# A change to a kernel

A Trainium2 kernel in raw Bass. Each change is traced through the code before it is run; then its result is given, and at the end why.

## The inputs

From the reference program:

~~~python
kernel_name = 'mk_prb_d1_jaxref_r4_10bb3b'
~~~

The reference program's inputs, by name, type and shape:

~~~text
L0_attn_x: float32 [1, 4096, 256]
L0_attn_W_in: float32 [256, 768]
L0_attn_b_in: float32 [768]
L0_attn_k0: float32 [1, 256, 128]
L0_attn_k1: float32 [1, 256, 128]
L0_attn_gamma: float32 [256]
L0_attn_beta: float32 [256]
L0_attn_W_out: float32 [256, 256]
L0_attn_b_out: float32 [256]
L0_ffn_w_gate: int32 [768, 256]
L0_ffn_w_up: int32 [768, 256]
L0_ffn_w_down: int32 [256, 768]
~~~

## The kernel

This version passes the check below. Parts that the changes do not touch are left out, as marked.

~~~python
import math
from contextlib import ExitStack
import concourse.bass as bass
from concourse import mybir
P = 128
ALU = mybir.AluOpType
ACT = mybir.ActivationFunctionType
F32 = mybir.dt.float32
F16 = mybir.dt.float16
BF16 = mybir.dt.bfloat16
I32 = mybir.dt.int32
U32 = mybir.dt.uint32
AX = mybir.AxisListType
def hyena_ffn_kernel(nc, x, W_in, b_in, k0, k1, gamma, beta, W_out, b_out, w_gate, w_up, w_down, out):
    T, D = x.shape[1], x.shape[2]
    K = k0.shape[2]
    H = w_gate.shape[0]
    NB = T // P
    KD = D // P
    HB = H // P
    CG = 16
    CH = CG // 2
    NG = D // CG
    CR = 32
# ... lines 25 to 51 stand in the diff
        return min(b for b in range(LAST) if blocks_by(b, late, early) > p)
    V_AT = [step_of(p, V_LATE, V_EARLY) for p in range(NB)]
    X_AT = [step_of(p, X_LATE, X_EARLY) for p in range(NB)]
    PB = 8
    NPB = NB // PB
    CHUNK = 512
    TPC = CHUNK // P
# ... lines 59 to 65 stand in the diff
    PER_V = D * 2 * W
    EPS = 1e-5
    TINY = 1e-30
    EXPONENT = 0x7F800000
    XN_MAX = 16.0
    TOP = 2.0 ** 15
# ... lines 72 to 78 stand in the diff
    taps_seq = nc.dram_tensor("taps_seq", [2 * PER_V + K], F16, kind="Internal").ap()
    with ExitStack() as ctx:
        def sb(name, shape, dt=F32):
            return ctx.enter_context(nc.sbuf_tensor(name, shape, dt))
        def sem(name):
            return ctx.enter_context(nc.semaphore(name))
        def bank(name):
            return ctx.enter_context(nc.psum_tensor(name, [P, 512], F32))
        res = sb("res", [P, NB, D])
        xT = sb("xT", [P, 4, T], F16)
# ... lines 89 to 93 left out
        wgu = sb("wgu", [P, HB, 2, KD, 2 * P], F16)
        wd = sb("wd", [P, HB // 2, 2, 2, D], F16)
# ... lines 96 to 104 left out
        mv = sb("mv", [P, NB, 2])
        lns = sb("lns", [P, 8, NB])
        minus_half = sb("minus_half", [P, 8])
# ... lines 108 to 116 left out
        flag = sb("flag", [P, 1], I32)
        ymax = sb("ymax", [P, NG, NB])
        gb_row = dgm[0:2 * KD, :]
        r1, r2, r1p, nmr, ls0, r2r = (lns[:, i, :] for i in range(6))
# ... lines 121 to 123 left out
        st = lns[:, 4:7, :]
        at = {}
        def borrow(name, flat, n):
            at[name] = at.get(name, 0) + n
            assert at[name] <= flat.shape[1]
# ... lines 129 to 154 left out
        x_bank = [bank_g, bank_u, bank_d[1]]
        w_bank = bank_d[0]
        y_bank = [*bank_p, bank_g, bank_u]
        o_bank = [*bank_c, *bank_d]
        half = 3 * D // 2
        x_loaded = [sem(f"x_loaded{i}") for i in range(NBATCH)]
        win_loaded, gb_loaded, bin_loaded, bout_loaded = sem("win_loaded"), sem("gb_loaded"), sem("bin_loaded"), sem("bout_loaded")
        k_loaded, wout_loaded, int_loaded = sem("k_loaded"), sem("wout_loaded"), [sem(f"int_loaded{i}") for i in range(3)]
        consts_ready = sem("consts_ready")
        dve_chain, pool_chain = sem("dve_chain"), sem("pool_chain")
        gb_tp, gnorm_ready, wsq_ready, norm_mm = sem("gb_tp"), sem("gnorm_ready"), sem("wsq_ready"), sem("norm_mm")
        bbc_ready, beta_mm, bsq_ready = sem("bbc_ready"), sem("beta_mm"), sem("bsq_ready")
        scl_ready, wgs_ready, wqh_ready, wql_ready, bias_ready = (
            sem("scl_ready"), [sem(f"wgs_ready{k}") for k in range(2)], sem("wqh_ready"), [sem(f"wql_ready{k}") for k in range(2)],
# ... lines 169 to 176 stand in the diff
        pm_ready, pm_tp, rm_ready, max_mm = sem("pm_ready"), sem("pm_tp"), sem("rm_ready"), sem("max_mm")
        ffn_consts = sem("ffn_consts")
        flag_ready, sc_ready, unit_tp, unit_h, unit_l = sem("flag_ready"), sem("sc_ready"), sem("unit_tp"), sem("unit_h"), sem("unit_l")
        proj_mm, proj_ev, vx_ready, vh_ready, vl_ready = (
            sem("proj_mm"), sem("proj_ev"), sem("vx_ready"), sem("vh_ready"), sem("vl_ready"))
        res_ready, bout_added = sem("res_ready"), sem("bout_added")
        band_loaded = [[sem(f"band_loaded{v}{h}") for h in range(2)] for v in range(2)]
        conv_mm = [sem(f"conv_mm{i}") for i in range(2)]
        lo_copied, c_added, y1_ready, y1h_ready, y1l_ready, y2_ready = (
            sem("lo_copied"), sem("c_added"), sem("y1_ready"), sem("y1h_ready"), sem("y1l_ready"), sem("y2_ready"))
        gate_mm, up_mm, sg_ready, h_ready, hh_ready, hl_ready, down_mm, folded = (
            sem("gate_mm"), sem("up_mm"), sem("sg_ready"), sem("h_ready"), sem("hh_ready"), sem("hl_ready"),
            sem("down_mm"), sem("folded"))
        wo_max, wo_tp, wo_rm, wo_all, wo_ready = sem("wo_max"), sem("wo_tp"), sem("wo_rm"), sem("wo_all"), sem("wo_ready")
        st_ready, ysc_ready, y_tp, yh_ready, yl_ready, out_mm, out_ready = (
            sem("st_ready"), sem("ysc_ready"), sem("y_tp"), sem("yh_ready"), sem("yl_ready"), sem("out_mm"), sem("out_ready"))
        out_stored = sem("out_stored")
        def c(i, n=1):
            return cst[:, i:i + n]
        C_MAX, C_REC, C_POW, C_SC = 0, 3, 6, 9
        C_GS, C_HS, C_FS, C_T = 12, 13, 14, 15
        C_OP, C_OM, C_OS = 16, 17, 18
        def col(ap, i):
            return ap[:, i:i + 1]
        def pair_src(q):
            if q < HB:
                return gu_f[:, 2 * q:2 * q + 2, :], c(C_SC + q // (HB // 2))
# ... lines 204 to 216 stand in the diff
            return None if G >= NG - 2 else NPB * (G // 2 + 1) + 2 * (G % 2)
        block = ctx.enter_context(nc.Block())
        @block.sync
        def _(sp):
            def load_x(m):
                s = slice(CUTS[m], CUTS[m + 1])
                sp.dma_start(res[:, s, :], x_v[:, s, :]).then_inc(x_loaded[m], 16)
            load_x(0)
            sp.dma_start(win[:, :, :], W_in.rearrange("(k p) n -> p k n", p=P)).then_inc(win_loaded, 16)
            load_x(1)
# ... lines 227 to 242 left out
            for G in range(NG):
                for v in range(2):
                    for h in range(2):
# ... lines 246 to 249 left out
                        elif G > 0:
# ... lines 251 to 259 left out
        def _(pe):
# ... lines 261 to 263 left out
            pe.wait_ge(gb_loaded, 32)
            nc.tensor.transpose(w_bank[:, 0:2 * KD], gb_row[:, :], ident32[0:2 * KD, 0:2 * KD]).then_inc(gb_tp, 1)
            pe.wait_ge(wsq_ready, 2)
            for i in range(2):
                for k in range(KD):
                    last = mm(bank_c[i][:, 0:half], ones16, wsq[:, k, i * half:(i + 1) * half], k == 0, k == KD - 1)
            last.then_inc(norm_mm, 1)
            def transpose_x(b):
                pe.wait_ge(xn_ready[NORM[b]], nth(NORM, b, NORM[b]))
                if b >= 3:
# ... lines 274 to 281 stand in the diff
                last.then_inc(x_tp, 1)
            def x1_evicted(j):
                if X1[j] == "A":
                    pe.wait_ge(x1a_ready, nth(X1, j, "A"))
                else:
                    pe.wait_ge(x1v_ready, nth(X1, j, "V"))
            def project_x1(b):
                if REVERSE[b] == "A":
                    pe.wait_ge(xra_ready, nth(REVERSE, b, "A"))
                else:
# ... lines 292 to 299 left out
                        n += 1
                last.then_inc(x1_mm, 1)
            def project(n, b):
                r = n // NPB
                o = bank_p[n % 2][:, (b % PB) * 2 * CR:(b % PB + 1) * 2 * CR].rearrange("p (i c) -> p i c", i=2)
                i = 0
                for e, f in ((0, 0), (1, 0), (0, 1)):
                    for k in range(KD):
                        w = wq[:, f, k, :].rearrange("p (i c) -> p i c", i=3)[:, 0:3:2, r * CR:(r + 1) * CR]
                        last = mm(o, xT[:, 2 * e + k, b * P:(b + 1) * P], w, i == 0, i == 5)
# ... lines 310 to 321 stand in the diff
                    for r in range(2):
                        last = nc.tensor.transpose(pair_bank(q)[:, (2 * k + r) * P:(2 * k + r + 1) * P], src[:, r, k * P:(k + 1) * P], ident32[:, :])
                last.then_inc(unit_tp, 1)
            def beta_weights(part):
                i, k = divmod(part, 3)
                cols = slice(i * half, (i + 1) * half)
                if part == 0:
                    pe.wait_ge(bbc_ready, 1)
                    pe.wait_ge(bin_loaded, 16)
                    pe.wait_ge(sdg_ready, 1)
                if k == 0 and i > 0:
                    pe.wait_ge(bias_ready, i)
                if k < KD:
                    mm(w_bank[:, 0:half], bbc[:, k, :], win[:, k, cols], k == 0, False)
                else:
                    mm(w_bank[:, 0:half], ident32[:, :], bin_row[:, cols], False, True).then_inc(beta_mm, 1)
            def scale_columns():
                pe.wait_ge(scl_ready, 1)
                for i in range(6):
                    last = mm(w_bank[:, i:i + 1], scl[:, i * P:(i + 1) * P], ident32[:, 0:1], True, True)
                last.then_inc(sdg_mm, 1)
            def first_stage(b):
                if b < NB:
                    transpose_x(b)
                if b in BETA:
                    beta_weights(BETA.index(b))
                if b == SDG - 1:
                    scale_columns()
                if b == min(V_AT[0], X_AT[0]):
                    pe.wait_ge(wqh_ready, 2)
                    for k in range(KD):
                        pe.wait_ge(wql_ready[k], 1)
                for p in range(blocks_by(b - 1, V_LATE, V_EARLY), blocks_by(b, V_LATE, V_EARLY)):
                    if p % PB == 0 and p // PB >= 2:
                        pe.wait_ge(proj_ev, p // PB - 1)
                    if p > min(b, NB - 1) - 3:
                        pe.wait_ge(xl_ready, p + 1)
                    last = project(p // PB, p)
                    if p % PB == PB - 1:
                        last.then_inc(proj_mm, 1)
                for p in range(blocks_by(b - 1, X_LATE, X_EARLY), blocks_by(b, X_LATE, X_EARLY)):
                    project_x1(p)
                prepare(b)
            def prepare(slot):
                if slot == FLAG_PE[0]:
                    pe.wait_ge(pm_ready, 1)
                    pe.wait_ge(bias_ready, 2)
                    nc.tensor.transpose(w_bank[:, 0:P], pmw[:, :], ident32[:, :]).then_inc(pm_tp, 1)
                if slot == FLAG_PE[1]:
                    pe.wait_ge(rm_ready, 1)
                    mm(w_bank[:, 0:16], ones[:, :], dgm[:, 0:16], True, True).then_inc(max_mm, 1)
                for q in range(PAIRS):
                    if PAIR_PE[q] == slot:
                        transpose_pair(q)
            def ffn_part(n, i, general):
                if n < 0:
                    return
                h = n % HB
# ... lines 380 to 387 stand in the diff
                        pe.wait_ge(free, n)
                    steps = [(e, f, k) for e, f in terms for k in range(KD)]
                    per = len(steps) / 4
                    for j in range(int(i % 4 * per), int((i % 4 + 1) * per)):
                        e, f, k = steps[j]
                        last = mm(o[:, :], wgu[:, u // 2, f, k, (u % 2) * P:(u % 2 + 1) * P], xT[:, 2 * e + k, tok], j == 0, j == len(steps) - 1)
                    if i % 4 == 3:
                        last.then_inc(done, 1)
                elif n >= 2:
# ... lines 397 to 402 stand in the diff
                    if h == 0 and n > 0:
                        pe.wait_ge(folded, 2 * (n // HB))
                terms = [(0, 0), (1, 0)] + ([(0, 1)] if general else [])
                t = i // 2
                o = bank_d[t // 2][:, (t % 2) * D:(t % 2 + 1) * D]
                for j in ((0,) if i % 2 == 0 else range(1, len(terms))):
                    e, f = terms[j]
                    last = mm(o, hhl[:, n % 3, e, t * P:(t + 1) * P], wd[:, h // 2, f, h % 2, :], h == 0 and j == 0 and t % 2 == 0,
                              h == HB - 1 and j == len(terms) - 1)
                if i == 7:
                    last.then_inc(down_mm, 1)
            def ffn_step(n, general):
                for i in range(16):
                    ffn_part(n, i, general)
            def convolve_beside(G, v, n, general):
                for i in range(CG):
                    if v == 1 and i == CH:
                        prepare(LAST + 6 * G + 4)
                    conv_channel(G, v, i)
                    ffn_part(n, i, general)
            def convolve_ahead(G, v, n, general):
                for i in range(8):
                    conv_channel(G, v, 2 * i)
                    conv_channel(G, v, 2 * i + 1)
                    ffn_part(n, i, general)
                for i in range(8, 16):
                    ffn_part(n, i, general)
            def project_beside(G, n, general):
                banks = banks_of(G)
                for i in range(16):
                    if i == 8:
                        prepare(LAST + 6 * G + 2)
                    if banks is not None:
                        m = banks + i // PB
                        if i % PB == 0:
                            pe.wait_ge(proj_ev, m - 1)
                        last = project(m, PB * (m % NPB) + i % PB)
                        if i % PB == PB - 1:
                            last.then_inc(proj_mm, 1)
                    ffn_part(n, i, general)
            def conv_channel(G, v, i):
# ... lines 444 to 446 left out
                if v == 0 and i == 0:
                    if g == 0:
                        pe.wait_ge(vh_ready, NPB * (r + 1))
                        pe.wait_ge(vl_ready, NPB * (r + 1))
# ... lines 451 to 469 left out
            def find_wo_max():
                pe.wait_ge(proj_ev, NPB * NR - 1)
# ... lines 472 to 476 left out
            def first_half(G, general):
                n = SG * G - LATE
                if G == NG - 2:
                    find_wo_max()
                prepare(LAST + 6 * G)
                if G < NG - 2:
                    convolve_beside(G, 0, n, general)
                else:
                    convolve_ahead(G, 0, n, general)
                if G == NG - 2:
                    spread_wo_max()
                prepare(LAST + 6 * G + 1)
            def second_half(G, general):
                n = SG * G - LATE
                project_beside(G, n + 1, general)
                prepare(LAST + 6 * G + 3)
                if G < NG - 1:
                    convolve_beside(G, 1, n + 2, general)
                else:
# ... lines 496 to 503 stand in the diff
                    ffn_step(n, general)
                for i in range(8):
                    down_part(STEPS - 2, i, general)
                pe.wait_ge(wo_ready, 1)
                pe.wait_ge(y2_ready, 2 * NG)
                transpose_y(0)
                transpose_y(1)
                for i in range(8):
                    down_part(STEPS - 1, i, general)
# ... lines 513 to 523 left out
            def project_out(b):
                pe.wait_ge(yh_ready, b + 1)
                pe.wait_ge(yl_ready, b + 1)
                if b >= 4:
                    pe.wait_ge(out_ready, b - 3)
                elif b >= 2:
                    pe.wait_ge(folded, 2 * NCHUNK - 3 + b)
                o = o_bank[b % 4][:, 0:D]
                n = 0
                for e, f in ((0, 0), (1, 0), (0, 1)):
                    for k in range(KD):
# ... lines 535 to 546 stand in the diff
                body(False)
            with pe.Else():
                body(True)
        @block.scalar
        def _(act):
            for dst, src, s in (
                *((gb_row[i * KD:(i + 1) * KD, :], a.rearrange("(k p) -> k p", p=P), gb_loaded) for i, a in enumerate((gamma, beta))),
                (bin_row[:, :], bass.AP(b_in.tensor, b_in.offset, [[0, P], [1, 3 * D]]), bin_loaded),
            ):
                act.dma_start(dst, src).then_inc(s, 16)
            act.wait_ge(consts_ready, 1)
            nc.scalar.activation(cst[:, 20:21], minus_half[:, 0:1], ACT.Silu)
# ... lines 559 to 568 left out
            def normalise(b):
                act.wait_ge(r_ready, batch_of(b) + 1)
                if b >= 4:
                    act.wait_ge(x_tp, b - 3)
                nc.scalar.activation(xn[:, b % 4, :], res[:, b, :], ACT.Identity, bias=col(nmr, b), scale=col(r1, b)).then_inc(xn_ready["A"], 1)
            def round_x(b):
                act.wait_ge(x_tp, b + 1)
                nc.scalar.copy(xT[:, 0:KD, b * P:(b + 1) * P],
                               x_bank[b % 3][:, 0:D].rearrange("p (k t) -> p k t", k=KD)).then_inc(xh_ready, 1)
            def reverse_x(b):
                act.wait_ge(xl_ready, b + 1)
                if b >= 4:
                    act.wait_ge(x1_mm, b - 3)
                nc.scalar.copy(xr[:, b % 4, :, ::-1], xT[:, :, b * P:(b + 1) * P]).then_inc(xra_ready, 1)
# ... lines 583 to 589 stand in the diff
            def round_v(n):
                r, m = divmod(n, NPB)
                act.wait_ge(vx_ready, n + 1)
                nc.scalar.copy(vhl[:, r % 2, 0, :, PB * m:PB * (m + 1)], vx[:, r % 2, 0, :, PB * m:PB * (m + 1)]).then_inc(vh_ready, 1)
            def round_pair(q):
                if q == 0:
                    act.wait_ge(sc_ready, 1)
                act.wait_ge(unit_tp, q + 1)
                nc.scalar.activation(pair_dst(q, 0), pair_bank(q)[:, :].rearrange("p (k t) -> p k t", k=2), ACT.Copy,
                                     scale=pair_src(q)[1]).then_inc(unit_h, 1)
            def prepare(slot):
                for q in range(PAIRS):
                    if PAIR_A[q] == slot:
# ... lines 603 to 605 left out
            for b in range(LAST):
# ... lines 607 to 622 left out
                if b in ROUND_V:
                    round_v(ROUND_V.index(b))
# ... lines 625 to 644 left out
            def round_y1(G, h):
                chans = slice(h * CH, (h + 1) * CH)
# ... lines 647 to 654 left out
            for G in range(NG):
                n = SG * G - LATE
                prepare(LAST + 6 * G)
                if G < NG - 2:
# ... lines 659 to 664 left out
                prepare(LAST + 6 * G + 1)
                if G < NG - 2:
# ... lines 667 to 673 left out
                prepare(LAST + 6 * G + 2)
                ffn(n + 1, [silu, round_h])
                if banks_of(G) is not None:
                    round_v(banks_of(G))
                prepare(LAST + 6 * G + 3)
                if G < NG - 1:
# ... lines 680 to 684 left out
                if banks_of(G) is not None:
                    round_v(banks_of(G) + 1)
                prepare(LAST + 6 * G + 4)
                if G < NG - 1:
# ... lines 689 to 693 left out
                prepare(LAST + 6 * G + 5)
            for n in range(STEPS - LATE, STEPS - 1):
# ... lines 696 to 718 left out
        def _(dve):
            chain = [0]
            def link(ins):
                chain[0] += 1
                ins.then_inc(dve_chain, 1)
                dve.wait_ge(dve_chain, chain[0])
# ... lines 725 to 728 left out
                return nc.vector.tensor_scalar(dst, dst, scale, None, ALU.mult)
            def block_stats(first, last):
                for b in range(first, last):
                    if b in CUTS:
                        dve.wait_ge(x_loaded[batch_of(b)], 16)
                    ins = nc.vector.bn_stats(stats[:, b % 8, :], res[:, b, :])
                ins.then_inc(half_stats, 1)
            def aggregate(first, last, batches):
                dve.wait_ge(half_stats, batches)
                for b in range(first, last):
# ... lines 739 to 744 stand in the diff
                nc.vector.tensor_scalar(xn[:, b % 4, :], res[:, b, :], col(r1, b), col(nmr, b), ALU.mult, ALU.add).then_inc(xn_ready["V"], 1)
            def split_x(b):
# ... lines 747 to 759 stand in the diff
                                        ALU.mult).then_inc(x1v_ready, 1)
            def reverse_x(b):
                dve.wait_ge(xl_ready, b + 1)
                dve.wait_ge(x1_mm, b - 3)
                nc.vector.tensor_copy(xr[:, b % 4, :, ::-1], xT[:, :, b * P:(b + 1) * P]).then_inc(xrv_ready, 1)
# ... lines 765 to 770 stand in the diff
                                        bank_p[n % 2][:, :].rearrange("p (b c) -> p c b", b=PB), r2b, ALU.mult).then_inc(proj_ev, 1)
            def split_pair(q):
                dve.wait_ge(unit_h, q + 1)
                nc.vector.scalar_tensor_tensor(out=pair_dst(q, 1), in0=pair_bank(q)[:, :].rearrange("p (k t) -> p k t", k=2),
                                               scalar=pair_src(q)[1], in1=pair_dst(q, 0), op0=ALU.mult,
                                               op1=ALU.subtract).then_inc(unit_l, 1)
            def column_scales():
                dve.wait_ge(norm_mm, 1)
                dve.wait_ge(bsq_ready, 1)
                for i in range(2):
                    cols = slice(i * half, (i + 1) * half)
                    last = nc.vector.scalar_tensor_tensor(out=tsq[:, cols], in0=bank_c[i][:, 0:half], scalar=4.0 * D,
                                                          in1=tsq[:, cols], op0=ALU.mult, op1=ALU.add)
                link(last)
                link(nc.vector.tensor_scalar(scl.bitcast(I32), tsq.bitcast(I32), 1, EXPONENT, ALU.logical_shift_right, ALU.bitwise_and))
                nc.vector.tensor_scalar(scl.bitcast(I32), scl.bitcast(I32), -1.0, float(205 << 23), ALU.mult, ALU.add).then_inc(scl_ready, 1)
# ... lines 787 to 790 left out
            def integer_max(i):
# ... lines 792 to 794 left out
                ins = nc.vector.tensor_reduce(pmw[:, i:i + 1], src.rearrange("p r d -> p (r d)"), AX.X, ALU.max, apply_absolute_value=True)
                if i == 8:
                    ins.then_inc(pm_ready, 1)
# ... lines 798 to 800 left out
            def input_bias(i):
                dve.wait_ge(beta_mm, i + 1)
                cols = slice(i * half, (i + 1) * half)
                nc.vector.tensor_tensor(bias[:, cols], w_bank[:, 0:half], scl[:, cols], ALU.mult).then_inc(bias_ready, 1)
            def weight_flag():
                dve.wait_ge(max_mm, 1)
                link(nc.vector.tensor_reduce(c(C_MAX, 3), w_bank[:, 0:9].rearrange("p (i t) -> p i t", t=3), AX.X, ALU.max))
                link(nc.vector.tensor_reduce(c(C_T), c(C_MAX, 3), AX.X, ALU.max))
                nc.vector.tensor_scalar(flag[:, :], c(C_T), EXACT, None, ALU.is_gt).then_inc(flag_ready, 1)
# ... lines 810 to 825 left out
            def prepare(slot):
                for i in range(9):
                    if MAXIMA[i] == slot:
                        integer_max(i)
                if slot == FLAG_V[0]:
                    dve.wait_ge(pm_tp, 1)
                    link(nc.vector.tensor_reduce(c(C_T), w_bank[:, 0:P], AX.X, ALU.max))
                    nc.vector.tensor_scalar(dgm[:, 0:16], ident32[:, 0:16], c(C_T), None, ALU.mult).then_inc(rm_ready, 1)
                if slot == FLAG_V[1]:
                    weight_flag()
                    weight_scales()
                if slot == FLAG_V[2]:
                    hidden_scale()
                if slot == FLAG_V[3]:
                    fold_scale()
                for q in range(PAIRS):
                    if PAIR_V[q] == slot:
                        split_pair(q)
            dve.wait_ge(gb_tp, 1)
            link(nc.vector.tensor_copy(gb[:, :, :].rearrange("p i k -> p (i k)"), w_bank[:, 0:2 * KD]))
            link(nc.vector.scalar_tensor_tensor(out=gnorm[:, 0:2, :], in0=gb[:, :, :], scalar=-1.0, in1=gb[:, :, :], op0=ALU.mult, op1=ALU.max))
            nc.vector.tensor_tensor(gnorm[:, 2, :], gnorm[:, 0, :], gnorm[:, 1, :], ALU.min)
            link(nc.vector.tensor_tensor(gnorm[:, 3, :], gnorm[:, 0, :], gnorm[:, 1, :], ALU.max))
            nc.vector.scalar_tensor_tensor(out=gnorm[:, 0, :], in0=gnorm[:, 2, :], scalar=0.5, in1=gnorm[:, 3, :],
                                           op0=ALU.mult, op1=ALU.add).then_inc(gnorm_ready, 1)
            block_stats(0, 4)
            aggregate(0, 4, 1)
            block_stats(4, 8)
            aggregate(4, 8, 2)
            column_scales()
            done = [8]
# ... lines 857 to 862 stand in the diff
                    n = STATS[b - 1]
                    aggregate(done[0] - n, done[0], 2 + sum(1 for t in STATS if t < b))
                for p in range(NB):
                    if X_AT[p] - 1 == b and REVERSE[p] == "V":
                        reverse_x(p)
                for j in range(NB // 2):
                    if X_AT[2 * j + 1] + 1 == b and X1[j] == "V":
                        evict_x1(j)
# ... lines 871 to 876 stand in the diff
                if b == max(STATS):
                    aggregate(NB - STATS[b], NB, 2 + len(STATS))
                if b == WLO:
                    split_input_weights()
                if b in BIAS:
                    input_bias(BIAS.index(b))
                if b == SDG:
                    dve.wait_ge(sdg_mm, 1)
                    nc.vector.tensor_copy(sdg[:, :], w_bank[:, 0:6]).then_inc(sdg_ready, 1)
                if b == KMAX:
                    dve.wait_ge(k_loaded, 64)
# ... lines 888 to 893 stand in the diff
                dve.wait_ge(up_mm, n + 1)
                nc.vector.scalar_tensor_tensor(out=sgh[:, n % 2, :], in0=bank_u[:, :], scalar=c(C_HS), in1=sgh[:, n % 2, :],
                                               op0=ALU.mult, op1=ALU.mult).then_inc(h_ready, 1)
            def split_h(n):
                dve.wait_ge(hh_ready, n + 1)
                nc.vector.tensor_tensor(hhl[:, n % 3, 1, :], sgh[:, n % 2, :], hhl[:, n % 3, 0, :], ALU.subtract).then_inc(hl_ready, 1)
            def fold(chunk):
                dve.wait_ge(down_mm, HB * (chunk + 1))
                dve.wait_ge(bout_added, TPC * (chunk + 1))
                for a in range(2):
                    tiles = res[:, TPC * chunk + 2 * a:TPC * chunk + 2 * a + 2, :].rearrange("p b d -> p (b d)")
                    nc.vector.scalar_tensor_tensor(out=tiles, in0=bank_d[a][:, :], scalar=c(C_FS), in1=tiles,
                                                   op0=ALU.mult, op1=ALU.add).then_inc(folded, 1)
            def add_halves(G, v, h):
# ... lines 908 to 911 left out
                nc.vector.tensor_tensor(y1f[:, h * CH:(h + 1) * CH, :], o[:, 0, :, :], conv_lo[:, h, :, :], ALU.add).then_inc(c_added, 1)
            def split_y1(G, h):
                chans = slice(h * CH, (h + 1) * CH)
# ... lines 915 to 950 left out
            earlier = stats[:, :, :].rearrange("p n s -> p (n s)")[:, 0:NB]
            for G in range(NG):
                n = SG * G - LATE
                prepare(LAST + 6 * G)
                if G == NG - 2:
                    diagonal_of_maxima()
                if G == NG - 1:
                    link(token_max(G - 1))
                elif G > 0:
                    token_max(G - 1)
                add_halves(G, 0, 0)
                if G < NG - 2:
# ... lines 963 to 968 left out
                prepare(LAST + 6 * G + 1)
                if n in FOLD_AT:
                    fold(FOLD_AT.index(n))
                if G < NG - 2:
# ... lines 973 to 980 left out
                prepare(LAST + 6 * G + 2)
                if banks_of(G) is not None:
# ... lines 983 to 985 left out
                prepare(LAST + 6 * G + 3)
                if banks_of(G) is not None:
# ... lines 988 to 990 left out
                if G == NG - 8:
                    output_scales()
                if G == NG - 6:
                    output_weights()
                if G == NG - 4:
                    output_maxima()
                if G == NG - 2:
                    scale_output_weights()
                if G == NG - 1:
                    split_output_weights()
                    nc.vector.tensor_reduce(earlier, ymax[:, 0:NG - 1, :].rearrange("p g b -> p b g"), AX.X, ALU.max)
                prepare(LAST + 6 * G + 4)
                add_halves(G, 1, 0)
                if G < NG - 1:
# ... lines 1005 to 1011 left out
                prepare(LAST + 6 * G + 5)
            link(token_max(NG - 1))
            split_h(STEPS - LATE - 1)
            for n in range(STEPS - LATE, STEPS):
                hidden(n)
                if n == STEPS - LATE:
                    link(nc.vector.tensor_tensor(st[:, 2, :], earlier, ymax[:, NG - 1, :], ALU.max))
# ... lines 1019 to 1023 left out
                if n in FOLD_AT:
                    fold(FOLD_AT.index(n))
# ... lines 1026 to 1031 left out
            def finish(b):
                dve.wait_ge(out_mm, b + 1)
                o = o_bank[b % 4][:, 0:D]
                nc.vector.scalar_tensor_tensor(out=res[:, b, :], in0=o, scalar=col(st[:, 1, :], b), in1=res[:, b, :],
                                               op0=ALU.mult, op1=ALU.add).then_inc(out_ready, 1)
# ... lines 1037 to 1044 left out
        def _(pool):
            chain = [0]
            def link(ins):
                chain[0] += 1
                ins.then_inc(pool_chain, 1)
                pool.wait_ge(pool_chain, chain[0])
            nc.gpsimd.memset(minus_half[:, :], -0.5)
# ... lines 1052 to 1057 left out
                                         pattern=[[-1, P]], channel_multiplier=1))
            link(nc.gpsimd.affine_select(out=flip, in_=flip, compare_op=ALU.not_equal, fill=1.0, base=1 - P,
                                         pattern=[[1, P]], channel_multiplier=1))
            nc.gpsimd.memset(kpd[:, :, :, :, :].rearrange("p h v e w -> p (h v e w)").bitcast(F32), 0.0).then_inc(consts_ready, 1)
            def first_scales(m):
                pool.wait_ge(stats_ready, m + 1)
                s = slice(CUTS[m], CUTS[m + 1])
                mean, var = mv[:, s, 0], mv[:, s, 1]
                half_power = minus_half[:, 0:s.stop - s.start]
                link(nc.gpsimd.tensor_scalar(ls0[:, s], var, EPS, None, ALU.add))
# ... lines 1068 to 1081 stand in the diff
                nc.gpsimd.tensor_scalar(xn[:, b % 4, :], res[:, b, :], col(r1, b), col(nmr, b), ALU.mult, ALU.add).then_inc(xn_ready["P"], 1)
            def add_bias(n):
                r, m = divmod(n, NPB)
                if n == 0:
                    pool.wait_ge(bias_ready, 2)
                pool.wait_ge(proj_ev, n + 1)
                tile = vx[:, r % 2, :, :, PB * m:PB * (m + 1)]
                row = bias[:, :]
                off = bass.AP(row.tensor, row.offset + r * CR, [row.ap[0], [2 * D, 2], [1, CR], [0, PB]])
                nc.gpsimd.tensor_tensor(tile, tile, off, ALU.add).then_inc(vx_ready, 1)
            def split_v(n):
                r, m = divmod(n, NPB)
                blocks = slice(PB * m, PB * (m + 1))
# ... lines 1095 to 1097 left out
            spans = ((kin[:, :, 0, ::-1], slice(P, 2 * P)), (kin[:, :, 1, :], slice(P - 1, 2 * P - 1)))
# ... lines 1099 to 1111 left out
            def add_x1_bias(G):
# ... lines 1113 to 1118 left out
                nc.gpsimd.tensor_tensor(tile, tile, off, ALU.add).then_inc(x1_biased, 1)
            def residual(b):
                pool.wait_ge(xn_ready[NORM[b]], nth(NORM, b, NORM[b]))
                link(nc.gpsimd.tensor_scalar(res[:, b, :], res[:, b, :], col(r1p, b), col(nmr, b), ALU.mult, ALU.add))
                nc.gpsimd.tensor_tensor(res[:, b, :], res[:, b, :], bout[:, :], ALU.add).then_inc(bout_added, 1)
# ... lines 1124 to 1126 left out
            def load_integers():
                pool.dma_start(gu_f[:, 0:HB, :], w_gate.rearrange("(u p) d -> p u d", p=P)).then_inc(int_loaded[0], 16)
                pool.dma_start(gu_f[:, HB:2 * HB, :], w_up.rearrange("(u p) d -> p u d", p=P)).then_inc(int_loaded[1], 16)
                for a in range(KD):
                    pool.dma_start(wd_f[:, :, a, :], w_down[a * P:(a + 1) * P, :].rearrange("p (j d) -> p j d", d=D)).then_inc(int_loaded[2], 16)
            first_scales(0)
            first_scales(1)
            for b in range(2, LAST):
                if b == INTS:
                    load_integers()
                if b in SCALES_1:
# ... lines 1138 to 1145 stand in the diff
                    scale_taps(TAPS.index(b))
                if b == TAPS[2]:
                    round_taps()
                if b in TAPS[3:]:
                    split_taps(TAPS.index(b) - 3)
                if b in ADD_BIAS:
                    add_bias(ADD_BIAS.index(b))
                if b in SPLIT_V:
                    split_v(SPLIT_V.index(b))
            split_v(3)
            add_x1_bias(0)
            pool.wait_ge(bout_loaded, 16)
            link(nc.gpsimd.tensor_scalar(r1p, r1, 1.0, None, ALU.add))
            residual(0)
            def residuals_of(G):
                first = 1 + sum(RESIDUALS[:G])
                return range(first, first + RESIDUALS[G])
            def gate_1(G, h):
                chans = slice(h * CH, (h + 1) * CH)
# ... lines 1165 to 1173 left out
            for G in range(NG):
# ... lines 1175 to 1178 left out
                if G < NG - 1:
                    add_x1_bias(G + 1)
                if banks_of(G) is not None:
# ... lines 1182 to 1187 left out
            for b in range(1 + sum(RESIDUALS), NB):
# ... lines 1189 to 1205 left out
~~~

## The check

Each version is built for the chip and then run in the instruction-level simulator with its race detector on. The run must end, and the outputs must be finite and agree with the reference within bounds. A version can fail by a data race, a semaphore race, a deadlock, NaN or inf, wrong values, a read of memory that it has not written, or a refusal by the build. The simulator fills memory that was never written with NaN and refuses most reads of bytes that still belong to an earlier tile.

## Change 1, to the kernel above

~~~diff
--- before.py
+++ after.py
@@ -25,27 +25,29 @@
     NR = D // CR
     CUTS = (0, 4, 8, 16, 24, NB)
     V_LATE, V_EARLY = 6, 3
-    X_LATE, X_EARLY = 5, 4
-    LAST = 42
-    FLIPS = (6, 8, 12, 20, 28)
+    X_LATE, X_EARLY = 9, 4
+    LAST = 44
+    R2_AT, FLIPS = (3, 8, 14, 21), (9, 14, 20, 27)
     NORM = "AAAAAAPAAPPPPPVPPPVPAPPPPVPPPVPP"
     REVERSE = "AAAAAVAAVAVAVAVAVVAAAAAAAAAAVVAA"
     X1 = "VAAAVAAVVVVVVVAV"
     STATS = {1: 1, 2: 2, 3: 1, 4: 4, 5: 1, 6: 2, 7: 1, 9: 3, 10: 2, 11: 1, 14: 4, 17: 2}
     WHI, WLO, PLO, SDG, KMAX = 3, 3, 3, 5, 6
     BETA, BIAS = (8, 9, 10, 12, 14, 16), (11, 16)
-    SCALES_1, SCALES_2 = (5, 11, 20), (2, 3, 6, 17, 24)
-    INTS = 8
+    SCALES_1 = (5, 11, 20)
+    INTS = 4
     TAPS = (7, 10, 11, 12, 15)
     ADD_BIAS, ROUND_V, SPLIT_V = (19, 20, 34, 37), (19, 23, 34, 37), (26, 28, 41)
-    MAXIMA = (20, 22, 42, 43, 44, 45, 46, 47, 47)
-    FLAG_PE, FLAG_V = (48, 49), (49, 50, 51, 52)
-    PAIR_PE = (50, 50, 51, 52, 53, 53, 55, 55, 57)
-    PAIR_A = (50, 51, 52, 52, 53, 54, 55, 56, 57)
-    PAIR_V = (50, 51, 52, 52, 53, 54, 55, 56, 57)
-    RESIDUALS = (0, 1, 2, 3, 3, 3, 2, 2, 2, 2, 2, 2, 2, 2, 2, 0)
-    FORK = 2
+    MAXIMA = (5, 8, 9, 10, 11, 12, 13, 14, 15)
+    FLAG_PE, FLAG_V = (17, 19), (18, 20, 24, 26)
+    PAIR_PE = (22, 24, 28, 33, 34, 35, 45, 46, 47)
+    PAIR_A = (22, 24, 28, 33, 34, 35, 45, 46, 47)
+    PAIR_V = (23, 25, 29, 34, 35, 36, 46, 47, 48)
+    RESIDUALS = (0, 3, 3, 3, 2, 2, 2, 2, 2, 2, 2, 2, 2, 2, 2, 0)
+    FORK = 24
     NBATCH = len(CUTS) - 1
+    R2_CUTS = (0, 8, 16, 24, NB)
+    R2_OPS = 14
     def blocks_by(b, late, early):
         return max(0, min(NB, 3 * (b - late + 1) // 2, b - early + 1))
     def step_of(p, late, early):
@@ -59,7 +61,7 @@
     NCHUNK = T // CHUNK
     STEPS = NCHUNK * HB
     SG = STEPS // NG
-    LATE = 8
+    LATE = 2
     PAIRS = 3 * HB // 2
     FOLD_AT = [HB * chunk + HB + 1 for chunk in range(NCHUNK - 1)]
     W = 2 * K
@@ -72,7 +74,7 @@
     KTOP = 2.0 ** 8
     EXACT = 2048.0
     Y1_SCALE = 0.5 / (TOP * K * KTOP)
-    assert LATE % SG == 2 and LATE > SG * FORK
+    assert LATE % SG == 2
     assert K == P and NB == 32 and KD == 2 and HB == 6 and SG == 3 and NR == NCHUNK and XN_MAX ** 2 >= D
     x_v = x.rearrange("o (b p) d -> p (o b) d", p=P)
     out_v = out.rearrange("o (b p) d -> p (o b) d", p=P)
@@ -169,8 +171,8 @@
             sem("bias_ready"))
         kscale_ready, kpad_ready, kpad_stored = sem("kscale_ready"), sem("kpad_ready"), sem("kpad_stored")
         sdg_mm, sdg_ready = sem("sdg_mm"), sem("sdg_ready")
-        half_stats, stats_ready, r_ready, r2_ready, r2r_ready = (
-            sem("half_stats"), sem("stats_ready"), sem("r_ready"), sem("r2_ready"), sem("r2r_ready"))
+        half_stats, stats_ready, r_ready, r2_step, r2r_ready = (
+            sem("half_stats"), sem("stats_ready"), sem("r_ready"), sem("r2_step"), sem("r2r_ready"))
         xn_ready, x_tp, xh_ready, xl_ready, xra_ready, xrv_ready = (
             {who: sem(f"xn_ready_{who}") for who in "APV"}, sem("x_tp"), sem("xh_ready"), sem("xl_ready"), sem("xra_ready"), sem("xrv_ready"))
         x1_mm, x1a_ready, x1v_ready, x1_biased = sem("x1_mm"), sem("x1a_ready"), sem("x1v_ready"), sem("x1_biased")
@@ -204,13 +206,19 @@
             j = q - HB
             return wd_f[:, j, :, :], c(C_SC + 2)
         def pair_bank(q):
-            return (*x_bank, w_bank)[q % 4]
+            if PAIR_PE[q] < NB:
+                return w_bank
+            return x_bank[q % 3] if q < HB else (w_bank, x_bank[2])[q % 2]
         def pair_dst(q, e):
             if q < HB:
                 return wgu[:, q, e, :, :]
             return wd[:, q - HB, e, :, :]
         def nth(table, b, who):
             return table[:b + 1].count(who)
+        def r2_part(m):
+            return slice(R2_CUTS[m], R2_CUTS[m + 1])
+        def r2_part_of(b):
+            return max(m for m in range(len(FLIPS)) if R2_CUTS[m] <= b)
         def batch_of(b):
             return max(m for m in range(NBATCH) if CUTS[m] <= b)
         def banks_of(G):
@@ -274,8 +282,8 @@
                     pe.wait_ge(xl_ready, b - 2)
                 if b in FLIPS:
                     m = FLIPS.index(b)
-                    s = slice(CUTS[m], CUTS[m + 1])
-                    pe.wait_ge(r2_ready, m + 1)
+                    s = r2_part(m)
+                    pe.wait_ge(r2_step, R2_OPS * (m + 1))
                     mm(x_bank[b % 3][:, D:D + s.stop - s.start], flip, r2[:, s], True, True)
                 for k in range(KD):
                     last = nc.tensor.transpose(x_bank[b % 3][:, k * P:(k + 1) * P], xn[:, b % 4, k * P:(k + 1) * P], ident32[:, :])
@@ -310,12 +318,13 @@
                         i += 1
                 return last
             def transpose_pair(q):
-                if q == 0:
+                earlier = [p for p in range(q) if pair_bank(p) is pair_bank(q)]
+                if earlier:
+                    pe.wait_ge(unit_l, earlier[-1] + 1)
+                elif pair_bank(q) is w_bank:
+                    pe.wait_ge(flag_ready, 1)
+                else:
                     pe.wait_ge(xl_ready, NB)
-                if q == 3:
-                    pe.wait_ge(flag_ready, 1)
-                if q >= 4:
-                    pe.wait_ge(unit_l, q - 3)
                 pe.wait_ge(int_loaded[q // 3], 16 if q < 6 else 32)
                 src, _ = pair_src(q)
                 for k in range(2):
@@ -380,8 +389,8 @@
                 tok = slice(n // HB * CHUNK, (n // HB + 1) * CHUNK)
                 terms = [(0, 0), (1, 0)] + ([(0, 1)] if general else [])
                 if n == 0 and i == 0:
-                    pe.wait_ge(unit_h, PAIRS)
-                    pe.wait_ge(unit_l, PAIRS)
+                    pe.wait_ge(unit_h, HB)
+                    pe.wait_ge(unit_l, HB)
                 if i < 8:
                     o, u, free, done = ((bank_g, h, sg_ready, gate_mm), (bank_u, HB + h, h_ready, up_mm))[i // 4]
                     if i % 4 == 0 and n > 0:
@@ -397,6 +406,9 @@
                     down_part(n - 2, i - 8, general)
             def down_part(n, i, general):
                 h = n % HB
+                if n == 0 and i == 0:
+                    pe.wait_ge(unit_h, PAIRS)
+                    pe.wait_ge(unit_l, PAIRS)
                 if i == 0:
                     pe.wait_ge(hh_ready, n + 1)
                     pe.wait_ge(hl_ready, n + 1)
@@ -496,8 +508,9 @@
                     convolve_ahead(G, 1, n + 2, general)
                 prepare(LAST + 6 * G + 5)
             def body(general):
-                second_half(FORK, general)
-                for G in range(FORK + 1, NG):
+                for b in range(FORK, LAST):
+                    first_stage(b)
+                for G in range(NG):
                     first_half(G, general)
                     second_half(G, general)
                 for n in range(STEPS - LATE, STEPS):
@@ -535,12 +548,8 @@
                         last = mm(o, yT[:, b % 4, 2 * e + k, :], wo[:, f, k, :], n == 0, n == 5)
                         n += 1
                 last.then_inc(out_mm, 1)
-            for b in range(LAST):
+            for b in range(FORK):
                 first_stage(b)
-            for G in range(FORK):
-                first_half(G, None)
-                second_half(G, None)
-            first_half(FORK, None)
             pe.wait_ge(flag_ready, 1)
             general = pe.value_load(flag[0:1, 0:1], min_val=0, max_val=1)
             with pe.If(general < 1):
@@ -583,7 +592,7 @@
             def evict_x1(j):
                 act.wait_ge(x1_mm, 2 * j + 2)
                 for b in (2 * j, 2 * j + 1):
-                    act.wait_ge(r2r_ready, batch_of(b) + 1)
+                    act.wait_ge(r2r_ready, r2_part_of(b) + 1)
                     o = bank_c[j % 2][:, (b % 2) * D:(b % 2 + 1) * D]
                     last = nc.scalar.activation(x1y2[:, :, b:b + 1].rearrange("p c o -> p (c o)"), o, ACT.Copy, scale=col(r2r, b))
                 last.then_inc(x1a_ready, 1)
@@ -739,6 +748,34 @@
                     ins = nc.vector.bn_aggr(mv[:, b, :], stats[:, b % 8, :])
                     if b + 1 in CUTS:
                         ins.then_inc(stats_ready, 1)
+            def second_scales(m, i):
+                s = r2_part(m)
+                r, v, t = r2[:, s], ls0[:, s], lns[:, 6, s]
+                if i == 0:
+                    dve.wait_ge(r_ready, batch_of(s.stop - 1) + 1)
+                else:
+                    dve.wait_ge(r2_step, R2_OPS * m + i)
+                if i == 0:
+                    ins = nc.vector.tensor_tensor(v, mv[:, s, 1], r1[:, s], ALU.mult)
+                elif i == 1:
+                    ins = nc.vector.tensor_tensor(v, v, r1[:, s], ALU.mult)
+                elif i == 2:
+                    ins = nc.vector.tensor_scalar(v, v, EPS, None, ALU.add)
+                elif i == 3:
+                    ins = nc.vector.tensor_scalar(t.bitcast(I32), v.bitcast(I32), 1, None, ALU.logical_shift_right)
+                elif i == 4:
+                    ins = nc.vector.tensor_scalar(r.bitcast(I32), t.bitcast(I32), -1.0, float(0x5F375A00), ALU.mult, ALU.add)
+                elif i % 3 == 2:
+                    ins = nc.vector.tensor_tensor(t, r, r, ALU.mult)
+                elif i % 3 == 0:
+                    ins = nc.vector.scalar_tensor_tensor(out=t, in0=t, scalar=-0.5, in1=v, op0=ALU.mult, op1=ALU.mult)
+                else:
+                    ins = nc.vector.scalar_tensor_tensor(out=r, in0=t, scalar=1.5, in1=r, op0=ALU.add, op1=ALU.mult)
+                ins.then_inc(r2_step, 1)
+            def second_scales_at(b, k):
+                for m in range(len(FLIPS)):
+                    if 0 <= 3 * (b - R2_AT[m]) + k < R2_OPS:
+                        second_scales(m, 3 * (b - R2_AT[m]) + k)
             def normalise(b):
                 dve.wait_ge(r_ready, batch_of(b) + 1)
                 dve.wait_ge(x_tp, b - 3)
@@ -747,13 +784,13 @@
                 dve.wait_ge(xh_ready, b + 1)
                 if b in FLIPS:
                     m = FLIPS.index(b)
-                    s = slice(CUTS[m], CUTS[m + 1])
+                    s = r2_part(m)
                     nc.vector.tensor_copy(r2r[:, s], x_bank[b % 3][:, D:D + s.stop - s.start]).then_inc(r2r_ready, 1)
                 nc.vector.tensor_tensor(xT[:, KD:2 * KD, b * P:(b + 1) * P], x_bank[b % 3][:, 0:D].rearrange("p (k t) -> p k t", k=KD),
                                         xT[:, 0:KD, b * P:(b + 1) * P], ALU.subtract).then_inc(xl_ready, 1)
             def evict_x1(j):
                 dve.wait_ge(x1_mm, 2 * j + 2)
-                dve.wait_ge(r2r_ready, batch_of(2 * j + 1) + 1)
+                dve.wait_ge(r2r_ready, r2_part_of(2 * j + 1) + 1)
                 pair = slice(2 * j, 2 * j + 2)
                 scales = bass.AP(r2r.tensor, r2r.offset + 2 * j, [r2r.ap[0], [0, D], [1, 2]])
                 nc.vector.tensor_tensor(x1y2[:, :, pair], bank_c[j % 2][:, :].rearrange("p (b c) -> p c b", b=2), scales,
@@ -765,6 +802,8 @@
             def scale_bank(n):
                 r, m = divmod(n, NPB)
                 dve.wait_ge(proj_mm, n + 1)
+                if n < NPB:
+                    dve.wait_ge(r2_step, R2_OPS * (r2_part_of(PB * n) + 1))
                 blocks = slice(PB * m, PB * (m + 1))
                 r2b = bass.AP(r2.tensor, r2.offset + PB * m, [r2.ap[0], [0, 2 * CR], [1, PB]])
                 nc.vector.tensor_tensor(vx[:, r % 2, :, :, blocks].rearrange("p i c b -> p (i c) b"),
@@ -857,6 +896,7 @@
             for b in range(1, LAST):
                 if b - 1 < NB:
                     split_x(b - 1)
+                second_scales_at(b, 0)
                 if b + 2 < NB and NORM[b + 2] == "V":
                     normalise(b + 2)
                 if b - 1 in STATS and 1 < b <= max(STATS):
@@ -871,6 +911,7 @@
                 for n in range(NPB):
                     if V_AT[PB * n + PB - 1] + 1 == b:
                         scale_bank(n)
+                second_scales_at(b, 1)
                 if b in STATS:
                     block_stats(done[0], done[0] + STATS[b])
                     done[0] += STATS[b]
@@ -888,6 +929,7 @@
                     link(nc.vector.tensor_reduce(kmax[:, 0, :, :], kin[:, :, :, :], AX.X, ALU.max, apply_absolute_value=True))
                     power_of_two(kmax[:, 1, :, :].rearrange("p h v -> p (h v)"), kmax[:, 0, :, :].rearrange("p h v -> p (h v)"),
                                  KTOP).then_inc(kscale_ready, 1)
+                second_scales_at(b, 2)
                 prepare(b)
             def hidden(n):
                 dve.wait_ge(sg_ready, n + 1)
@@ -1068,14 +1110,6 @@
                 link(nc.gpsimd.tensor_tensor(r1[:, s], ls0[:, s], half_power, ALU.pow))
                 link(nc.gpsimd.tensor_tensor(nmr[:, s], mean, r1[:, s], ALU.mult))
                 nc.gpsimd.tensor_scalar(nmr[:, s], nmr[:, s], -1.0, None, ALU.mult).then_inc(r_ready, 1)
-            def second_scales(m):
-                s = slice(CUTS[m], CUTS[m + 1])
-                var = mv[:, s, 1]
-                half_power = minus_half[:, 0:s.stop - s.start]
-                link(nc.gpsimd.tensor_tensor(ls0[:, s], var, r1[:, s], ALU.mult))
-                link(nc.gpsimd.tensor_tensor(ls0[:, s], ls0[:, s], r1[:, s], ALU.mult))
-                link(nc.gpsimd.tensor_scalar(ls0[:, s], ls0[:, s], EPS, None, ALU.add))
-                nc.gpsimd.tensor_tensor(r2[:, s], ls0[:, s], half_power, ALU.pow).then_inc(r2_ready, 1)
             def normalise(b):
                 pool.wait_ge(r_ready, batch_of(b) + 1)
                 pool.wait_ge(x_tp, b - 3)
@@ -1138,8 +1172,6 @@
                     first_scales(SCALES_1.index(b) + 2)
                 if b + 2 < NB and NORM[b + 2] == "P":
                     normalise(b + 2)
-                if b in SCALES_2:
-                    second_scales(SCALES_2.index(b))
                 if b == PLO:
                     split_input_weights()
                 if b in TAPS[:2]:
~~~

### Trace

1. Hunks in order.
 - Tables: X_LATE 9, LAST 44, four FLIPS, R2_AT, INTS 4, new MAXIMA/FLAG/PAIR slots, RESIDUALS, FORK 24, R2_CUTS, R2_OPS.
 - LATE 8 to 2, and one assert loosened.
 - `r2_ready` becomes `r2_step`.
 - `pair_bank` is remapped over w_bank and x_bank; helpers `r2_part` and `r2_part_of` are added.
 - PE `transpose_x` flip slice and wait; `transpose_pair` waits; unit waits split between `ffn_part` and `down_part`; fork position.
 - ACT `evict_x1` wait.
 - DVE gains `second_scales`, its three call sites, and changed waits in `split_x`, `evict_x1` and `scale_bank`.
 - Pool loses `second_scales`.

2. Slots of the new r2 chain. Op index is `3 * (b - R2_AT[m]) + k`, with 14 ops. Part 0 runs b=3 to b=7,k=1; part 1 runs b=8..12; part 2 b=14..18; part 3 b=21..25. Parts do not overlap, so `R2_OPS * m + i` equals the increments already issued. All increments come from DVE, a strict FIFO queue, so `r2_step` counts 14, 28, 42, 56 at the part ends.

3. Inputs of the chain. Op 0 waits `r_ready, batch_of(s.stop - 1) + 1`: 2, 3, 4, 5. Pool supplies these before its loop, then at steps 5, 11, 20, against DVE steps 3, 8, 14, 21. Stats blocks reach 16 by DVE step 4, 24 within step 10, 32 at step 17, and are aggregated before the DVE steps that need the scales. No cycle. `r_ready` follows Pool's last use of `ls0` in that slice, so reuse as `v` is ordered. `t` is `lns[:, 6, s]`, part of `st`, whose printed use is after the G loop.

4. Legality and value. The operands are SBUF fp32 or int32 views with equal shapes. Does int arithmetic spoil the seed? The Trainium skill states that VectorE computes in fp32, exact only below 2^24. Op 4 rounds about 2^29 by tens, harmless in a seed; 0x5F375A00 has nine zero low bits and is exact in fp32. The shift uses the raw-bit mode, as `scl` does. Ops 5..13 are three Newton rounds: t=r·r, t=-0.5·t·v, r=(t+1.5)·r. That converges to fp32 accuracy. Each op waits for the one before, so same-engine read-after-write is covered.

5. Readers of r2. PE at b=9, 14, 20, 27 waits for 14, 28, 42, 56, complete at DVE 7, 12, 18, 25. DVE step 7 splits block 6 and needs no PE step 9. The flip writes columns 256..263 of `x_bank[b % 3]` after `xl_ready, b - 2`, and `split_x(b)` copies them before its `xl_ready` increment. `scale_bank(0..3)` at steps 12, 19, 27, 35 waits for the same counts; later n follow on the same queue.

6. x1 schedule. `blocks_by` with 9,4 gives 1, 3, 4, 6, 7, 9 at b=9..14, and b-3 from 19; X_AT = 9, 10, 10, 11, 12, 12, 13, 14, 14, 15, 16, 16, ..., 35. DVE evicts pair 0 at 11; its `r2r_ready` 1 comes at step 10. Pair 4 is evicted at 16, with count 2 at 15. Pair 8 is evicted at 22, count 3 at 21. Pair 12 is evicted at 30, count 4 at 28. DVE reversals: p=5 at step 11 needs x1_mm 2 (PE 10); p=14 at 17 needs 11 (PE 16); p=28 at 31 needs 25 (PE 28). No circle. ACT's loop lines are left out.

7. Flag path in w_bank. Beta parts end at PE 16 and bias reads at DVE 16. PE 17 waits pm_ready (DVE 15) and `bias_ready, 2`; DVE 18 reads; PE 19 waits rm_ready, raised after that read; DVE 20 reads and raises flag_ready; PE 22 pair 0 waits flag_ready. Each overwrite of the bank has the reader's increment before it.

8. Pairs. Banks: q0..2 w_bank; q3..5 x_bank 0, 1, 2; q6 w_bank, q7 x_bank[2], q8 w_bank. Waits: q0 flag_ready; q1 and q2 unit_l 1 and 2; q3..5 `xl_ready, NB`; q6 unit_l 3; q7 6; q8 7. `unit_l` follows `unit_h`, so both bank readers have ended. PE 24 needs DVE 23's split, which needs ACT 22's round and PE 22: progress. Whether ACT calls `prepare(b)` inside its first loop is in left-out lines; PE and DVE print the call. sc_ready comes from step 20, before ACT 22.

9. FFN with LATE 2. n=3G-2, so G=0 gives -2, -1, 0; negative n returns. n=0 starts in `convolve_beside(0, 1, 0)`, after slots 45..47 were issued. The FFN steps read wgu rows 0..5, and `unit_h, HB` with `unit_l, HB` at n=0 covers them.

10. Folds. FOLD_AT is 7, 13, ..., 43, met at G=3, 5, ..., 15. Residual counts: 1 + 31 = 32 blocks, leaving an empty tail. At G=3 ten are planned against 4 needed; at G=15 thirty-two against 28. `down_mm` 6 is raised in `ffn_part(7)`, before PE needs the fold at n=8. The tail runs n=46, 47 on PE and DVE; some tail lines are left out.

11. Fork. PE runs steps 0..23, loads the flag after flag_ready (DVE 20), then both bodies hold steps 24..43 and all G. `first_stage` keeps no build state in its printed lines, and both branches raise the same counts. No printed wait elsewhere names FORK.

12. Integer loads at Pool step 4. `load_integers` has no wait. Could gu_f overlap something live at steps 4..7, or wgu something live from 22? The borrow lines are left out, so this cannot be closed. DVE's first maxima at step 5 belong to a function whose wait line is also left out; PE prints `pe.wait_ge(int_loaded[q // 3], ...)`.

13. Removed block. Pool's r2 ops took their `link` waits with them; `chain[0]` is counted at build time and stays consistent. `r2_ready` remains in no printed line.

14. Weighing. Every printed dependency closes. The riskiest printed access is PE's reuse of w_bank for pair 0 at step 22, closed by `pe.wait_ge(flag_ready, 1)`. What remains is unseen aliasing of borrowed storage under the earlier integer loads and weight writes, which would be a data race. The forecast is a pass, with that reservation.

Verdict before the run: it passes the check (chance of passing: 66 in 100).

### Result

The version passed the check.

## Why change 1 passed

A near version deadlocked:

~~~text
DeadlockException: Deadlock detected!
simulate(): machine quiescent with 29 timeline(s) still parked — deadlock:
  core 0 I-11614: parked on SemWait { wait: SyncWait { sync_type: semaphore, id: 140, ant_name: Some("r2r_ready"), wait_mode: sem_ge_imm, wait_value: Some(1), wait_reg: None }, receive_overhead_ns: 8 }
  core 0 I-12677: parked on SemWait { wait: SyncWait { sync_type: semaphore, id: 140, ant_name: Some("r2r_ready"), wait_mode: sem_ge_imm, wait_value: Some(1), wait_reg: None }, receive_overhead_ns: 7 }
[cut]
~~~

From that version to this one:

~~~diff
--- before.py
+++ after.py
@@ -26,7 +26,7 @@
     CUTS = (0, 4, 8, 16, 24, NB)
     V_LATE, V_EARLY = 6, 3
-    X_LATE, X_EARLY = 5, 4
+    X_LATE, X_EARLY = 9, 4
     LAST = 44
-    R2_AT, FLIPS = (3, 10, 18), (9, 16, 24)
+    R2_AT, FLIPS = (3, 8, 14, 21), (9, 14, 20, 27)
     NORM = "AAAAAAPAAPPPPPVPPPVPAPPPPVPPPVPP"
     REVERSE = "AAAAAVAAVAVAVAVAVVAAAAAAAAAAVVAA"
@@ -47,5 +47,5 @@
     FORK = 24
     NBATCH = len(CUTS) - 1
-    R2_CUTS = (0, 8, 16, NB)
+    R2_CUTS = (0, 8, 16, 24, NB)
     R2_OPS = 14
     def blocks_by(b, late, early):
@@ -219,5 +219,5 @@
             return slice(R2_CUTS[m], R2_CUTS[m + 1])
         def r2_part_of(b):
-            return max(m for m in range(3) if R2_CUTS[m] <= b)
+            return max(m for m in range(len(FLIPS)) if R2_CUTS[m] <= b)
         def batch_of(b):
             return max(m for m in range(NBATCH) if CUTS[m] <= b)
@@ -774,5 +774,5 @@
                 ins.then_inc(r2_step, 1)
             def second_scales_at(b, k):
-                for m in range(3):
+                for m in range(len(FLIPS)):
                     if 0 <= 3 * (b - R2_AT[m]) + k < R2_OPS:
                         second_scales(m, 3 * (b - R2_AT[m]) + k)
~~~

DVE waits here on increments that its own queue makes. `evict_x1(j)` waits for `r2r_ready`, which only `split_x(b)` raises, for `b in FLIPS`, at DVE step b + 1. Code rule: a pair's eviction step, `X_AT[2 * j + 1] + 1`, must not come before that split's step. At equal steps `split_x(b - 1)` comes first.

With `X_LATE, X_EARLY = 9, 4`, X_AT[1] is 10, so pair 0 is evicted at step 11, after `split_x(9)` at step 10. Pairs 4, 8 and 12 are evicted at 16, 22 and 30, against flips split at 15, 21 and 28.

The near version had `X_LATE, X_EARLY = 5, 4` with the first flip still at 9. X_AT[1] was then 6, so DVE waited at step 7 for count 1, due from its own step 10. The message shows two parks on `r2r_ready` value 1: likely DVE's pair 0 and ACT's pair 1 (`X1` begins "VA"). The kernel before the change also had X_LATE 5, but its first flip was 6, split at the start of step 7, just ahead of the eviction.

X_LATE 9 with the near version's flip at 16 would likely stop too, pair 4 at step 16 against a split at 17: not run.

On a chip. No chip run of this version is shown, and a pass in the simulator leaves that open.

The trace in hindsight. The forecast was right. Step 6 decided it: it set pair 0's eviction at 11 against count 1 at step 10, and did the same for pairs 4, 8 and 12, which is the order the near version broke. One slip: step 1 lists `split_x` among the changed waits, but the diff changes only its slice, to `r2_part(m)`; nothing later rests on it. Step 14 called the reuse of w_bank the riskiest access, while the near run points to `r2r_ready`. Steps 8 (ACT's call of `prepare`), 10 (tail) and 12 (borrowed storage, the integer-load waits) rested on left-out lines. The pass settles these doubts for the simulator: no race was reported from loading integers at step 4, and ACT's unseen order did not stop the run.

To carry over. When a table moves both a producer's and a consumer's step on one in-order queue, compute for the first item of each part the step of the wait and of the increment. At equal steps, read which call stands first in the loop body.
